# A change to a kernel

A Trainium2 kernel in Tile for eight cores. Each change is traced through the code before it is run; then its result is given, and at the end why.

## The inputs

From the reference program:

~~~python
kernel_name = 'mk_hybrid_d1_jaxref_r8_18f616'
~~~

The reference program's inputs, by name, type and shape, before any split over the cores:

~~~text
L0_attn_a_x: bfloat16 [16, 256, 128]
L0_attn_a_c_attn_w: bfloat16 [384, 128]
L0_attn_a_c_attn_b: bfloat16 [384]
L0_attn_a_q2l_w: bfloat16 [32, 8]
L0_attn_a_q2l_b: bfloat16 [32]
L0_attn_a_kv2l_w: bfloat16 [32, 8]
L0_attn_a_kv2l_b: bfloat16 [32]
L0_attn_a_l2o_w: bfloat16 [8, 32]
L0_attn_a_l2o_b: bfloat16 [8]
L0_attn_a_wqk_w: bfloat16 [32, 32]
L0_attn_a_wqk_b: bfloat16 [32]
L0_attn_a_cproj_w: bfloat16 [128, 128]
L0_attn_a_cproj_b: bfloat16 [128]
L0_attn_b_Wq: bfloat16 [128, 128]
L0_attn_b_bq: bfloat16 [128]
L0_attn_b_Wk: bfloat16 [128, 128]
L0_attn_b_bk: bfloat16 [128]
L0_attn_b_Wv: bfloat16 [128, 128]
L0_attn_b_bv: bfloat16 [128]
L0_attn_b_Wo: bfloat16 [128, 128]
L0_attn_b_bo: bfloat16 [128]
L0_ffn_gate_w: bfloat16 [128, 8]
L0_ffn_gate_b: bfloat16 [8]
L0_ffn_w1: bfloat16 [8, 128, 512]
L0_ffn_b1: bfloat16 [8, 512]
L0_ffn_w2: bfloat16 [8, 512, 128]
L0_ffn_b2: bfloat16 [8, 128]
~~~

## The kernel

This version passes the check below.

~~~python
import numpy as np
import ml_dtypes
from contextlib import ExitStack
import concourse.tile as tile
from concourse import mybir
BF = mybir.dt.bfloat16
F32 = mybir.dt.float32
ALU = mybir.AluOpType
ACTF = mybir.ActivationFunctionType
AX = mybir.AxisListType
ET = mybir.EngineType
NB = 2
T = 256
EPS = 1e-5
def input_shard_spec():
    return {"L0_attn_a_x": (("core_a", "core_b", "hbm"), None, None)}
def _consts():
    L = 32
    inv = 1.0 / 10000.0 ** (np.arange(0, L, 2, dtype=np.float32) / L)
    fr = np.outer(np.arange(T, dtype=np.float32), inv)
    cos = np.repeat(np.cos(fr), 2, axis=-1).T
    sin = np.repeat(np.sin(fr), 2, axis=-1).T
    hd = np.arange(128)
    P = np.zeros((32, 32), np.float32)
    for i in range(16):
        P[2 * i, 2 * i + 1] = -1
        P[2 * i + 1, 2 * i] = 1
    ip = np.zeros((128, 64), np.float32)
    ip[:32, :32] = np.eye(32)
    ip[:32, 32:] = P.T
    a = [("ident", np.eye(128)),
         ("m16", (hd[:, None] // 8 == np.arange(16)[None, :]).astype(np.float32)),
         ("m4", (hd[:, None] // 32 == np.arange(4)[None, :]).astype(np.float32)),
         ("ip", ip)]
    d = [("tri", np.triu(np.ones((128, 128))))]
    c = [("m16x", np.kron(np.eye(16), np.ones((8, 32)))), ("m4x", np.kron(np.eye(4), np.ones((32, 32))))]
    b = [("cos", np.tile(cos, (4, 1))), ("sin", np.tile(sin, (4, 1)))] + d
    res = []
    for grp in (a, b, c):
        offs, o = {}, 0
        for k, v in grp:
            offs[k] = (o, v.shape[1])
            o += v.shape[1]
        res.append((np.concatenate([v for _, v in grp], axis=1).astype(ml_dtypes.bfloat16), offs))
    return res
SAFE = 1e25
LAT = {"V": 130, "A": 210, "P": 200, "G": 120}
BUFS = {"big": 2, "sm": 3, "ya": 1}
VPEN = 1500
UPP = 0.5
EXP = 5
ATT = 0
POOL0 = ("sm|big", "sm")
POOL1 = ("sm|big", "sm|big")
TICK, PHASE = 3413.0, 1699.0
class Merge:
    def __init__(self):
        self.free = {k: 0.0 for k in LAT}
        self.ev = {}
        self.live = []
        self.slots = {k: [] for k in BUFS}
        self.last = None
        self.table = None
        self.cols = {}
        self.weight = 1.0
    def restart(self, keep):
        self.free = {k: 0.0 for k in LAT}
        for k in set(self.ev) - set(keep):
            del self.ev[k]
        for k in keep:
            self.ev[k] = 0
        self.slots = {k: [] for k in BUFS}
        self.table, self.cols = None, {}
    def spawn(self, gen, prio=0, lag=0):
        rq = next(gen, None)
        if rq is not None:
            self.live.append([prio, gen, rq, lag])
    def pe_time(self, s, d):
        while d > 0:
            i = int((s - PHASE) // TICK)
            hot = self.cols.get(i - 1, 0) >= 3060
            streak = hot and self.cols.get(i - 2, 0) >= 3060
            rate = 1.0 if not hot else 1.625 if streak else 2.0
            end = PHASE + (i + 1) * TICK
            n = min(d, (end - s) * rate)
            self.cols[i] = self.cols.get(i, 0) + n * 1.2 * self.weight
            d -= n
            s += n / rate
        return s
    def rel(self, slot, t):
        self.slots[slot[0]][slot[1]] = t
    def run(self):
        while self.live:
            best = None
            for t in self.live:
                rq = t[2]
                if rq[0] == "ev":
                    if rq[1] not in self.ev:
                        continue
                    cand = (-1e9, t[0], t, None, 0)
                else:
                    r = rq[2]
                    pool = None
                    if len(rq) > 3 and rq[3]:
                        opts = []
                        for pool in rq[3].split("|"):
                            sl = self.slots[pool]
                            i = len(sl) - BUFS[pool]
                            v = 0 if i < 0 else sl[i]
                            if v is not None:
                                opts.append((max(r, v), len(opts), pool))
                        if not opts:
                            continue
                        r, _, pool = min(opts)
                    cand = None
                    for eng, d, pen in rq[1] if rq[0] == "*" else ((rq[0], rq[1], 0),):
                        st = max(self.free[eng], r)
                        if len(rq) > 4 and self.table not in (None, rq[4]):
                            st += 1283
                        if cand is None or st + d + pen < cand[0][0]:
                            cand = ((st + d + pen, st), eng, d)
                    (_, st), eng, d = cand
                    cand = (st + t[3], t[0] - (UPP if pool == "big" else 0), t, (eng, d, pool), st)
                if best is None or cand[:2] < best[:2]:
                    best = cand
            assert best is not None, [(t[1].__qualname__, t[2]) for t in self.live]
            _, _, t, pick, st = best
            rq = t[2]
            if pick is None:
                val = self.ev[rq[1]]
            else:
                eng, d, pool = pick
                self.chosen = eng
                e = st + d
                if eng == "P":
                    self.weight = getattr(d, "w", 1.0)
                    e = self.pe_time(st, d)
                self.free[eng] = e
                val = e + LAT[eng]
                if len(rq) > 4:
                    self.table = rq[4]
                if pool:
                    self.last = (pool, len(self.slots[pool]))
                    self.slots[pool].append(None)
            try:
                t[2] = t[1].send(val)
            except StopIteration:
                self.live.remove(t)
class Weighted(float):
    def __new__(cls, v, w):
        self = super().__new__(cls, v)
        self.w = w
        return self
def kernel(tc, ins, outs):
    nc = tc.nc
    V, S, G, PE, SP = nc.vector, nc.scalar, nc.gpsimd, nc.tensor, nc.sync
    out = outs[0]
    x_in = ins["L0_attn_a_x"]
    A = lambda n: ins["L0_attn_a_" + n]
    Bn = lambda n: ins["L0_attn_b_" + n]
    Fn = lambda n: ins["L0_ffn_" + n]
    (blob_a, offs_a), (blob_b, offs_b), (blob_c, offs_c) = _consts()
    ca_dram = nc.inline_tensor(blob_a, name="const_a")
    cb_dram = nc.inline_tensor(blob_b, name="const_b")
    cc_dram = nc.inline_tensor(blob_c, name="const_c")
    zero_dram = nc.inline_tensor(np.zeros((1, 8, 512), ml_dtypes.bfloat16), name="const_z")
    with ExitStack() as es:
        es.enter_context(nc.allow_low_precision("bf16 operands"))
        es.enter_context(nc.allow_non_contiguous_dma("weights"))
        wp = es.enter_context(tc.sbuf_pool(name="wp", bufs=1))
        ap_ = es.enter_context(tc.sbuf_pool(name="act", bufs=2))
        a1 = es.enter_context(tc.sbuf_pool(name="act1", bufs=1))
        hp = es.enter_context(tc.sbuf_pool(name="hp", bufs=10))
        big = es.enter_context(tc.psum_pool(name="big", bufs=BUFS["big"]))
        sm = es.enter_context(tc.psum_pool(name="sm", bufs=BUFS["sm"]))
        yap = es.enter_context(tc.psum_pool(name="yap", bufs=1))
        ya_bank = yap.tile([128, 512], F32, name="ya_bank")
        M = Merge()
        ev = M.ev
        csa = wp.tile([128, blob_a.shape[1]], BF, name="csa")
        csb = wp.tile([128, blob_b.shape[1]], BF, name="csb")
        csc = wp.tile([128, blob_c.shape[1]], BF, name="csc")
        def C(n, parts=128):
            t, offs = (csa, offs_a) if n in offs_a else (csb, offs_b) if n in offs_b else (csc, offs_c)
            o, w = offs[n]
            return t[0:parts, o:o + w]
        def psum(pool, shape, nm, dt=F32):
            return (big if pool == "big" else sm).tile(shape, dt, tag=pool, name=nm)
        x0 = [wp.tile([128, 2, 128], BF, name=f"x0_{b}") for b in range(NB)]
        cw = wp.tile([128, 3, 128], BF, name="cw")
        q2l = wp.tile([32, 8], BF, name="q2l")
        kv2l = wp.tile([32, 8], BF, name="kv2l")
        wqk = wp.tile([32, 32], BF, name="wqk")
        l2oT = wp.tile([32, 8], BF, name="l2oT")
        cb = wp.tile([128, 3], BF, name="cb")
        wqkb = wp.tile([128, 1], BF, name="wqkb")
        kvb = wp.tile([32, 1], BF, name="kvb")
        lob = wp.tile([1, 8], BF, name="lob")
        lrow = wp.tile([128, 4, 32], BF, name="lrow")
        cpw = wp.tile([128, 128], BF, name="cpw")
        cpb = wp.tile([128, 128], BF, name="cpb")
        bob = wp.tile([128, 128], BF, name="bob")
        bw = wp.tile([128, 4, 128], BF, name="bw")
        bb = wp.tile([128, 3], BF, name="bb")
        w1r = wp.tile([128, 8, 512], BF, name="w1r")
        w1z = wp.tile([128, 8, 512], BF, name="w1z")
        gwr = wp.tile([128, 8], BF, name="gwr")
        gwz = wp.tile([128, 8], BF, name="gwz")
        w2 = wp.tile([128, 8, 4, 128], BF, name="w2")
        b2p = wp.tile([128, 128], BF, name="b2p")
        nhalf = wp.tile([128, 2], F32, name="nhalf")
        topv = [wp.tile([128, 2, 8], F32, name=f"topv{b}") for b in range(NB)]
        xn = [wp.tile([128, 2, 128], BF, name=f"xn{b}") for b in range(NB)]
        rT = [wp.tile([128, 2, 128], BF, name=f"rT{b}") for b in range(NB)]
        va_t = [[wp.tile([128, 2, 16, 9], BF, name=f"va{l}{b}") for b in range(NB)] for l in range(2)]
        wbp = [wp.tile([128, 16, 32], BF, name=f"wb{j}") for j in range(2)]
        xv = lambda b: x_in[b].rearrange("(p t) c -> p t c", t=2)
        r1 = lambda a: a.rearrange("(a n) -> a n", a=1)
        V.memset(lrow[:], 0.0)
        for b in range(NB):
            V.memset(xn[b][:, :, 0:1], 1.0)
        V.memset(nhalf[:], -0.5)
        V.memset(b2p[:], 0.0)
        V.memset(gwz[0:1], 0.0)
        SP.dma_start(x0[0][:], xv(0))
        S.dma_start(cw[:], A("c_attn_w").rearrange("(j p) c -> p j c", p=128))
        G.dma_start(cb[:], A("c_attn_b").rearrange("(j p) -> p j", p=128))
        SP.dma_start(kv2l[:], A("kv2l_w")[:, :])
        S.dma_start(csa[:], ca_dram[:, :])
        G.dma_start(lrow[0:1, 1], r1(A("kv2l_b")))
        SP.dma_start(q2l[:], A("q2l_w")[:, :])
        S.dma_start(csc[:], cc_dram[:, :])
        SP.dma_start(x0[1][:], xv(1))
        S.dma_start(csb[:], cb_dram[:, :])
        SP.dma_start(lrow[0:1, 0], r1(A("q2l_b")))
        SP.dma_start(wqk[:], A("wqk_w")[:, :])
        S.dma_start(wqkb[:], A("wqk_b").rearrange("(p o) -> p o", o=1).unsqueeze(0).to_broadcast([4, 32, 1]))
        S.dma_start(l2oT[:], A("l2o_w").rearrange("o l -> l o"))
        SP.dma_start(kvb[:], A("kv2l_b").rearrange("(p o) -> p o", o=1))
        SP.dma_start(lob[:], r1(A("l2o_b")))
        SP.dma_start(cpb[:], r1(A("cproj_b")).to_broadcast([128, 128]))
        SP.dma_start(cpw[:], A("cproj_w")[:, :])
        SP.dma_start(gwr[1:128], Fn("gate_w")[1:128, :])
        SP.dma_start(gwr[0:1], r1(Fn("gate_b")))
        SP.dma_start(gwz[1:128], Fn("gate_w")[0:1, :].to_broadcast([127, 8]))
        SP.dma_start(w1r[1:128], Fn("w1")[:, 1:128].rearrange("e d f -> d e f"))
        SP.dma_start(w1r[0:1], Fn("b1").rearrange("(a e) f -> a e f", a=1))
        SP.dma_start(w1z[1:128], Fn("w1")[:, 0:1].rearrange("e d f -> d e f").to_broadcast([127, 8, 512]))
        SP.dma_start(w1z[0:1], zero_dram[:, :, :])
        for j, n in enumerate(("Wq", "Wk", "Wv", "Wo")):
            SP.dma_start(bw[:, j], Bn(n)[:, :])
        for j, n in enumerate(("bq", "bk", "bv")):
            SP.dma_start(bb[:, j:j + 1], Bn(n).rearrange("(p o) -> p o", o=1))
        SP.dma_start(b2p[0:8], Fn("b2")[:, :])
        SP.dma_start(w2[:], Fn("w2").rearrange("e (p k) d -> p e k d", k=4))
        SP.dma_start(bob[:], r1(Bn("bo")).to_broadcast([128, 128]))
        W = {}
        flat = lambda t: t.rearrange("p a b -> p (a b)")
        def prep_a():
            def tl(src, shape, nm):
                d = wp.tile([32] + shape, BF, name=nm)
                V.tensor_copy(d[:], src.unsqueeze(1).to_broadcast([32] + shape))
                return d[:].rearrange("p h d -> p (h d)")
            reps = wp.tile([128, 96], BF, name="reps")
            def replicate(src, r, lo, hi, ip, nm):
                f = yield "V", 100, r
                t = tl(src, [16, 8], nm)
                f = yield "P", 70, max(f, 4100), "sm"
                slot = M.last
                ps = psum("sm", [128, 96], nm + "_ps")
                PE.matmul(ps[:, lo:hi], lhsT=t, rhs=ip, start=True, stop=True)
                f = yield "V", 140, f
                V.tensor_copy(reps[:, lo:hi], ps[:, lo:hi])
                M.rel(slot, f)
                return t, f
            tk, f1 = yield from replicate(kv2l[:], 3200, 32, 96, C("ip", 32), "tk")
            def bd(src, w, nm, mask, n, f):
                d = wp.tile([128, n, w], BF, name=nm)
                dense = mask.endswith("x")
                f = yield "V", 65 + (0.55 if dense else 1.05) * n * w, f
                m = C(mask).rearrange("p (n w) -> p n w", w=w) if dense else C(mask).unsqueeze(2).to_broadcast([128, n, w])
                V.tensor_tensor(d[:], src.unsqueeze(1).to_broadcast([128, n, w]), m, op=ALU.mult)
                W[nm] = d
                return f
            def fold(j, bdn, lr, w, nm, f):
                n = 16 * w
                f = yield "P", 2 * n * 0.83, f, "sm"
                slot = M.last
                ps = psum("sm", [128, 512], nm + "_ps")
                PE.matmul(ps[:, 0:n], lhsT=C("ident"), rhs=lrow[:, lr, 0:w].unsqueeze(1).to_broadcast([128, 16, w]), start=True, stop=False)
                PE.matmul(ps[:, 0:n], lhsT=W["cwc"][:, j], rhs=flat(W[bdn][:]), start=False, stop=True)
                d = wp.tile([128, n], BF, name=nm)
                f = yield "A", 51 + 0.83 * n, f
                S.copy(d[:], ps[:, 0:n])
                M.rel(slot, f)
                W[nm] = d
                ev[nm] = f
            def rest(f1, fc, fg):
                wqp = wp.tile([32, 16, 2], BF, name="wqp")
                w3 = wqk[:].rearrange("p (i two) -> p i two", two=2)
                f = yield "G", 300, 6000
                G.tensor_copy(wqp[:, :, 0:1], w3[:, :, 1:2])
                G.tensor_scalar_mul(wqp[:, :, 1:2], w3[:, :, 0:1], -1.0)
                f = yield "V", 300, f
                t4 = tl(wqk[:], [4, 32], "wqk4")
                t4p = tl(wqp[:].rearrange("p i two -> p (i two)"), [4, 32], "wqp4")
                wqkbc = wp.tile([128, 1], F32, name="wqkbc")
                V.tensor_copy(wqkbc[:], wqkb[:])
                W["wqkbc"] = wqkbc
                f = yield "P", 400, f, "sm"
                slot = M.last
                rep = psum("sm", [128, 512], "rep2")
                W["rep2"] = wp.tile([128, 64], BF, name="reps2")
                PE.matmul(rep[:, 0:32], lhsT=t4, rhs=C("ip", 32)[:, 0:32], start=True, stop=True)
                PE.matmul(rep[:, 32:64], lhsT=t4p, rhs=C("ip", 32)[:, 0:32], start=True, stop=True)
                PE.matmul(rep[:, 64:72], lhsT=tk, rhs=l2oT[:], start=True, stop=True)
                PE.matmul(rep[0:1, 80:88], lhsT=kvb[:], rhs=l2oT[:], start=True, stop=True)
                reps2 = W["rep2"]
                f1 = yield "V", 100, f
                V.tensor_copy(reps2[:], rep[:, 0:64])
                f2 = yield from bd(reps2[:, 0:32], 32, "bdw", "m4x", 4, f1)
                f2 = yield from bd(reps2[:, 32:64], 32, "bdwp", "m4x", 4, f1)
                ev["wqk"] = f2
                f2 = yield from bd(rep[:, 64:72], 8, "bdv", "m16", 16, f)
                f = yield "V", 70, f
                V.tensor_tensor(lrow[0:1, 3, 0:8], rep[0:1, 80:88], lob[:], op=ALU.add)
                M.rel(slot, f)
                yield from fold(2, "bdv", 3, 8, "wva", max(f2, fc, f))
            kb2 = lrow[0:1, 1].rearrange("a (i two) -> a i two", two=2)
            lr2 = lrow[0:1, 2].rearrange("a (i two) -> a i two", two=2)
            cwc = wp.tile([128, 3, 128], BF, name="cwc")
            W["cwc"] = cwc
            def centre(j, n):
                G.tensor_tensor(cwc[:, j:j + n], cw[:, j:j + n], cw[:, j:j + n, 0:1].to_broadcast([128, n, 128]), op=ALU.subtract)
                G.tensor_copy(cwc[:, j:j + n, 0], cb[:, j:j + n])
            fc = yield "G", 480, 3900
            centre(1, 1)
            fq = yield "G", 480, 4800
            centre(0, 1)
            fg = yield "G", 350, 4800
            G.tensor_scalar_mul(lr2[:, :, 0:1], kb2[:, :, 1:2], -1.0)
            G.tensor_copy(lr2[:, :, 1:2], kb2[:, :, 0:1])
            fv = yield "G", 480, 4800
            centre(2, 1)
            M.spawn(rest(f1, fv, fg), 0.5)
            f2 = yield from bd(reps[:, 32:64], 32, "bdk", "m16x", 16, f1)
            M.spawn(fold(1, "bdk", 1, 32, "wkl", max(f2, fc)), 0)
            _, f1 = yield from replicate(q2l[:], 4200, 0, 32, C("ip", 32)[:, 0:32], "tq")
            f2 = yield from bd(reps[:, 0:32], 32, "bdq", "m16x", 16, f1)
            M.spawn(fold(0, "bdq", 0, 32, "wql", max(f2, fq)), 0.1)
            f2 = yield from bd(reps[:, 64:96], 32, "bdkp", "m16x", 16, f1)
            M.spawn(fold(1, "bdkp", 2, 32, "wkp", max(f2, fc, fg)), 0.2)
        def prep_cp():
            yield "ev", "wva"
            f = yield "P", 110, 9000, "sm"
            slot = M.last
            ps = psum("sm", [128, 128], "cpT_ps", BF)
            PE.transpose(ps[:], cpw[:], C("ident"))
            d = wp.tile([128, 128], BF, name="cpT")
            f = yield "*", (("A", 160, 0), ("V", 140, 0)), f
            if M.chosen == "A":
                S.copy(d[:], ps[:])
            else:
                V.tensor_copy(d[:], ps[:])
            M.rel(slot, f)
            W["cpT"] = d
            ev["cpT"] = f
            x0b = [wp.tile([128, 2, 128], F32, name=f"x0b{b}") for b in range(NB)]
            for b in range(NB):
                f = yield "G", 620, 9000
                G.tensor_tensor(x0b[b][:], x0[b][:], cpb[:].unsqueeze(1).to_broadcast([128, 2, 128]), op=ALU.add)
            W["x0b"] = x0b
            ev["x0b"] = f
        def small():
            for l in range(2):
                for b in range(NB):
                    yield "G", 150, 6500
                    G.memset(va_t[l][b][:, :, :, 8:9], 1.0)
            ev["va1"] = 0
            for b in range(NB):
                yield "G", 300, 7000
                G.memset(rT[b][:], 0.0)
                G.memset(topv[b][:], 3e38)
            for j in range(2):
                yield "G", 500, 8000
                G.memset(wbp[j][:], 0.0)
            ev["zeros"] = 0
        def prep_w1():
            yield "ev", "wqk"
            gf = wp.tile([128, 8], F32, name="gf")
            gw = wp.tile([128, 2, 8], BF, name="gw")
            f = 10000
            for i in range(3):
                f = yield "V", 75, f
                if i == 0:
                    V.tensor_tensor(gf[:], gwr[:], gwz[:], op=ALU.subtract)
                elif i == 1:
                    V.tensor_copy(gw[:, 0], gf[:])
                else:
                    V.tensor_tensor(gw[:, 1], gf[:], gw[:, 0], op=ALU.subtract)
            w1 = wp.tile([128, 8, 512], BF, name="w1")
            fm = f
            for e in range(8):
                f = yield "*", (("V", 335, 0), ("G", 1105, 0)), 15000
                (V if M.chosen == "V" else G).tensor_tensor(w1[:, e], w1r[:, e], w1z[:, e], op=ALU.subtract)
                fm = max(f, fm)
            W["w1"], W["gw"] = w1[:].rearrange("p e (q k) -> p e k q", k=4), gw
            ev["w1"] = fm
        def prep_b():
            yield "ev", "q011"
            yield "ev", "zeros"
            d = wp.tile([128, 3, 128], BF, name="bw_c")
            f = yield "V", 470, 18000
            V.tensor_tensor(d[:], bw[:, 0:3], bw[:, 0:3, 0:1].to_broadcast([128, 3, 128]), op=ALU.subtract)
            V.tensor_copy(d[:, :, 0], bb[:])
            for j in range(4):
                f1 = yield "P", 110, f, "sm"
                slot = M.last
                ps = psum("sm", [128, 128], "bT_ps", BF)
                PE.transpose(ps[:], d[:, j] if j < 3 else bw[:, 3], C("ident"))
                f1 = yield "V", 140, f1
                if j < 2:
                    V.tensor_copy(wbp[j][:, :, 0:8], ps[:].rearrange("p (h d) -> p h d", d=8))
                    W["wqb" if j == 0 else "wkb"] = flat(wbp[j][:])
                else:
                    o_ = wp.tile([128, 128], BF, name=f"bT{j}")
                    V.tensor_copy(o_[:], ps[:])
                    W["wvb" if j == 2 else "woT"] = o_
                M.rel(slot, f1)
            ev["wb"] = f1
        def layernorm(b, x, r, natural):
            st = ap_.tile([128, 2, 6], F32, name=f"st{b}")
            mv = ap_.tile([128, 2, 2], F32, name=f"mv{b}")
            rs = ap_.tile([128, 2], F32, name=f"rs{b}")
            n = xn[b]
            f = yield "V", 404, r
            for t in range(2):
                V.bn_stats(st[:, t], x[:, t])
            f = yield "V", 150, f
            for t in range(2):
                V.bn_aggr(mv[:, t], st[:, t])
            f = yield "V", 70, f
            V.tensor_scalar(rs[:], mv[:, :, 1], EPS, None, op0=ALU.add)
            f = yield "G", 680, f
            G.tensor_tensor(rs[:], rs[:], nhalf[:], op=ALU.pow)
            for t in range(2):
                f = yield "V", 230, f if t == 0 else 0
                V.tensor_scalar(n[:, t, 1:128], x[:, t, 1:128], mv[:, t, 0:1], rs[:, t:t + 1], op0=ALU.subtract, op1=ALU.mult)
            f = yield "P", 220, f, "sm"
            slot = M.last
            ps = psum("sm", [128, 2, 128], "xT_ps", BF)
            for t in range(2):
                PE.transpose(ps[:, t], n[:, t], C("ident"))
            xT = ap_.tile([128, 256], BF, name=f"xT{b}")
            f = yield "V", 330 if natural else 200, f
            if natural:
                V.tensor_copy(xT[:].rearrange("c (p t) -> c t p", t=2), ps[:])
            else:
                V.tensor_copy(xT[:], ps[:].rearrange("p t c -> p (t c)"))
            M.rel(slot, f)
            return xT, f
        def v_proj(l, b, xT, wv, f, key):
            yield "ev", "va1"
            f = yield "P", 220, f, "sm"
            slot = M.last
            ps = psum("sm", [128, 2, 128], "v_ps")
            for t in range(2):
                PE.matmul(ps[:, t], lhsT=xT[:, t * 128:(t + 1) * 128], rhs=wv[:], start=True, stop=True)
            va = va_t[l][b]
            f = yield "V", 332, f
            V.tensor_copy(va[:, :, :, 0:8], ps[:].rearrange("p t (h d) -> p t h d", d=8))
            M.rel(slot, f)
            ev[key] = f
        def proj(w, g2, xT, f, pool="sm"):
            f = yield "P", 430, f, pool
            slot = M.last
            ps = psum(slot[0], [128, 2, 256], "pj")
            for i in range(2):
                g = 2 * g2 + i
                PE.matmul(ps[:, i], lhsT=w[:, g * 128:(g + 1) * 128], rhs=xT[:], start=True, stop=True)
            return ps, slot, f
        cosb = C("cos").unsqueeze(1).to_broadcast([128, 2, 256])
        sinb = C("sin").unsqueeze(1).to_broadcast([128, 2, 256])
        def rope(w, tabs, names, b, g2, xT, f):
            ps, slot, f = yield from proj(w, g2, xT, f, POOL0[b])
            mul, left = 602, 602 * len(tabs)
            f0 = yield "*", (("A", 478, 222), ("V", 602, 0)), f
            d = [ap_.tile([128, 2, 256], BF, name=f"{n}{b}") for n in names]
            i = 0
            src = ps
            if M.chosen == "A":
                mul = 335
                src = ap_.tile([128, 2, 256], BF, name=f"p{names[0]}{b}")
                S.copy(src[:], ps[:])
                M.rel(slot, f0)
                f = f0
            else:
                V.tensor_tensor(d[0][:], src[:], tabs[0], op=ALU.mult)
                i = 1
            for j in range(i, len(tabs)):
                f0 = yield "V", mul, f
                V.tensor_tensor(d[j][:], src[:], tabs[j], op=ALU.mult)
            if mul == 602:
                M.rel(slot, f0)
            return d, f0
        def evac(dst, ps, slot, f, bias=None):
            f = yield "*", (("A", 480 if bias is None else 570, 0), ("V", 600 if bias is None else 660, 0)), f
            if M.chosen == "A":
                if bias is None:
                    S.copy(dst, ps[:])
                else:
                    S.activation(dst, ps[:], ACTF.Identity, bias=bias)
            elif bias is None:
                V.tensor_copy(dst, ps[:])
            else:
                V.tensor_scalar(dst, ps[:], bias, None, op0=ALU.add)
            M.rel(slot, f)
            return f
        def q_a(b, g2, xT, f0, qT):
            fw = yield "ev", "wql"
            (qc, qs), f = yield from rope(W["wql"], (cosb, sinb), ("qc", "qs"), b, g2, xT, max(f0, fw))
            fw = yield "ev", "wqk"
            f = yield "P", 860, max(f, fw), POOL0[b]
            slot = M.last
            pf = psum(slot[0], [128, 2, 256], "pf")
            PE.matmul(flat(pf[:]), lhsT=flat(W["bdw"][:]), rhs=flat(qc[:]), start=True, stop=False)
            PE.matmul(flat(pf[:]), lhsT=flat(W["bdwp"][:]), rhs=flat(qs[:]), start=False, stop=True)
            f = yield from evac(qT[:, 2 * g2:2 * g2 + 2], pf, slot, f, W["wqkbc"][:])
            ev[f"q0{b}{g2}"] = f
        def k_a(b, g2, xT, f0, kT):
            fw = yield "ev", "wkl"
            (kc,), f1 = yield from rope(W["wkl"], (cosb,), ("kc",), b, g2, xT, max(f0, fw))
            fw = yield "ev", "wkp"
            (ks,), f2 = yield from rope(W["wkp"], (sinb,), ("ks",), b, g2, xT, max(f0, fw))
            f = yield "*", (("V", 335, 0), ("G", 1105, 0)), max(f1, f2)
            (V if M.chosen == "V" else G).tensor_tensor(kT[:, 2 * g2:2 * g2 + 2], kc[:], ks[:], op=ALU.add)
            ev[f"k0{b}{g2}"] = f
        def qk_b(b, g2, w, xT, f0, dst, key):
            ps, slot, f = yield from proj(W[w], g2, xT, f0, POOL1[b])
            f = yield from evac(dst[:, 2 * g2:2 * g2 + 2], ps, slot, f)
            ev[f"{key}1{b}{g2}"] = f
        scr = wp.tile([1, 2], F32, name="scr")
        V.memset(scr[:], 0.0)
        def preload(key, func, table):
            if all(f"{key}{b_}" in ev for b_ in range(NB)):
                S.activation(scr[:, 0:1], scr[:, 1:2], func)
                M.free["A"] += 1283 + 95
                M.table = table
        def attention(l, b, qT, kT, scale, prio):
            va = va_t[l][b]
            Ps, left = {}, [6]
            safe = mode["safe"]
            negm = ap_.tile([128, 256], BF, name=f"negm{b}") if safe else None
            def row_max():
                f = yield from gate([0, 1])
                mx = ap_.tile([128, 2, 4, 4], F32, name=f"smx{b}")
                mr = ap_.tile([128, 2, 4, 32], BF, name=f"smr{b}")
                V.memset(mr[:], 0.0)
                for t in range(2):
                    n = 128 * (t + 1)
                    for half in range(2):
                        for pr in range(2):
                            f = yield "P", 540, f, "big"
                            slot = M.last
                            ps = psum("big", [128, 2, 2, 256], "s_ps")
                            for gi in range(2):
                                for ri in range(2):
                                    g, r = 2 * half + gi, 2 * pr + ri
                                    PE.matmul(ps[:, ri, gi, 0:n], lhsT=qT[32 * r:32 * r + 32, g, 128 * t:128 * t + 128],
                                              rhs=kT[32 * r:32 * r + 32, g, 0:n], start=True, stop=True)
                            f = yield "V", 1100, f
                            for ri in range(2):
                                V.tensor_tensor(ps[:, ri, :, n - 128:n], ps[:, ri, :, n - 128:n],
                                                smask[:].unsqueeze(1).to_broadcast([128, 2, 128]), op=ALU.min)
                                V.tensor_reduce(mx[:, t, 2 * half:2 * half + 2, 2 * pr + ri], ps[:, ri, :, 0:n], axis=AX.X, op=ALU.max)
                            M.rel(slot, f)
                    f = yield "V", 100, f
                    V.tensor_scalar(mr[:, t, :, 0:16], mx[:, t].rearrange("p g r -> p (g r)").unsqueeze(1).to_broadcast([128, 4, 16]),
                                    -1.0, None, op0=ALU.mult)
                f = yield "P", 220, f, "sm"
                slot = M.last
                ps = psum("sm", [128, 2, 128], "mT_ps", BF)
                for t in range(2):
                    PE.transpose(ps[:, t], mr[:, t].rearrange("p r h -> p (r h)"), C("ident"))
                f = yield "V", 200, f
                V.tensor_copy(negm[:], ps[:].rearrange("p t q -> p (t q)"))
                M.rel(slot, f)
                ev[f"negm{l}{b}"] = f
            def shift(o, g, r, lo):
                if safe:
                    c = 32 * r + 4 * g + r
                    PE.matmul(o, lhsT=C("ident")[32 * r:32 * r + 16, c:c + 1].to_broadcast([16, 128]),
                              rhs=negm[32 * r:32 * r + 16, lo:256], start=False, stop=True)
            def exp_select(ps, slot, p, f, masked, n, gdur, key):
                f = yield "A", 904, f, None, "exp"
                S.activation(p[:], ps[:], ACTF.Exp, scale=scale)
                M.rel(slot, f)
                left[0] -= 1
                if left[0] == 0:
                    ev[f"exp{l}{b}"] = f
                    preload(f"exp{l}", ACTF.Gelu, "gelu")
                f = yield "*", (("G", gdur, 0), ("V", 600 if n == 4 else 335, 1e9 if safe else VPEN)), f
                if M.chosen == "G":
                    G.affine_select(masked, masked, pattern=[[0, 2], [0, n], [1, 128]],
                                    compare_op=ALU.is_ge, fill=0.0, base=0, channel_multiplier=-1)
                else:
                    V.tensor_tensor(masked, masked, C("tri").unsqueeze(1).unsqueeze(1).to_broadcast([128, 2, n, 128]), op=ALU.mult)
                ev[key] = f
            def gate(halves):
                f = 0
                for h in halves:
                    f = max(f, (yield "ev", f"q{l}{b}{h}"), (yield "ev", f"k{l}{b}{h}"))
                if l == 1:
                    for bb_ in range(NB):
                        f = max(f, (yield "ev", f"gelu0{bb_}") - 900)
                return f
            def gate_exp(halves):
                f = yield from gate(halves)
                if safe:
                    f = max(f, (yield "ev", f"negm{l}{b}"))
                return f
            def p0(half, pr):
                f = yield from gate_exp([half])
                f = yield "P", Weighted(540, 0.4), f, "big"
                slot = M.last
                ps = psum("big", [128, 2, 2, 256], "s_ps")
                for gi in range(2):
                    for ri in range(2):
                        g, r = 2 * half + gi, 2 * pr + ri
                        PE.matmul(ps[:, ri, gi], lhsT=kT[32 * r:32 * r + 32, g, 0:128],
                                  rhs=qT[32 * r:32 * r + 32, g, :], start=True, stop=not safe)
                        shift(ps[:, ri, gi], g, r, 0)
                p = a1.tile([128, 2, 2, 256], BF, name=f"P0_{b}{half}{pr}")
                Ps[half, pr] = p
                yield from exp_select(ps, slot, p, f, p[:, :, :, 0:128], 2, 580, f"P{l}{b}{half}{pr}")
            def p1(pr):
                f = yield from gate_exp([0, 1])
                f = yield "P", Weighted(540, 0.4), f, "big"
                slot = M.last
                ps = psum("big", [128, 2, 4, 128], "s_ps")
                for g in range(4):
                    for ri in range(2):
                        r = 2 * pr + ri
                        PE.matmul(ps[:, ri, g], lhsT=kT[32 * r:32 * r + 32, g, 128:256],
                                  rhs=qT[32 * r:32 * r + 32, g, 128:256], start=True, stop=not safe)
                        shift(ps[:, ri, g], g, r, 128)
                p = a1.tile([128, 2, 4, 128], BF, name=f"P1_{b}{pr}")
                Ps[pr] = p
                yield from exp_select(ps, slot, p, f, p[:], 4, 1030, f"P{l}{b}{pr}")
            def av(half, pr, ya):
                f = max((yield "ev", f"P{l}{b}{half}{pr}"), (yield "ev", f"P{l}{b}{pr}"))
                f = yield "P", Weighted(400, 0.1), f
                for gi in range(2):
                    for ri in range(2):
                        g = 2 * half + gi
                        h = g * 4 + 2 * pr + ri
                        a, c = Ps[half, pr][:, ri, gi], Ps[pr][:, ri, g]
                        PE.matmul(ya[:, 0, h], lhsT=a[:, 0:128], rhs=va[:, 0, h], start=True, stop=True)
                        PE.matmul(ya[:, 1, h], lhsT=a[:, 128:256], rhs=va[:, 0, h], start=True, stop=False)
                        PE.matmul(ya[:, 1, h], lhsT=c, rhs=va[:, 1, h], start=False, stop=True)
                return f
            if safe:
                M.spawn(row_max(), prio, lag[b])
            M.spawn(p0(0, 0), prio, lag[b])
            M.spawn(p0(0, 1), prio + 0.01, lag[b])
            M.spawn(p1(0), prio + 0.02, lag[b])
            M.spawn(p1(1), prio + 0.03, lag[b])
            M.spawn(p0(1, 0), prio + 0.04, lag[b])
            M.spawn(p0(1, 1), prio + 0.05, lag[b])
            yield "ev", f"v{l}{b}"
            f = max((yield "ev", f"P{l}{b}00"), (yield "ev", f"P{l}{b}0"))
            yield "P", 20, f, "ya"
            slot = M.last
            ya = ya_bank[:, 0:288].rearrange("p (t h d) -> p t h d", t=2, h=16)
            for half, pr in ((0, 0), (0, 1), (1, 0), (1, 1)):
                f = yield from av(half, pr, ya)
            rc = rca[:, 2 * l + b]
            yn = ap_.tile([128, 2, 16, 8], BF, name=f"yn{b}")
            f = yield "V", 265, f
            V.reciprocal(rc, ya[:, :, :, 8])
            ev[f"rc{l}{b}"] = f
            f = yield "V", 335, f
            V.tensor_tensor(yn[:], ya[:, :, :, 0:8], rc.unsqueeze(3).to_broadcast([128, 2, 16, 8]), op=ALU.mult)
            M.rel(slot, f)
            f = yield "P", 220, f, "sm"
            slot = M.last
            yp = psum("sm", [128, 2, 128], "yp", BF)
            for t in range(2):
                PE.transpose(yp[:, t], yn[:, t].rearrange("p h d -> p (h d)"), C("ident"))
            yT = ap_.tile([128, 256], BF, name=f"yT{b}")
            f = yield "V", 200, f
            V.tensor_copy(yT[:], yp[:].rearrange("p t c -> p (t c)"))
            M.rel(slot, f)
            return yT, f
        def out_proj(yT, wT, x, nm, f):
            f = yield "P", 220, f, "sm"
            slot = M.last
            ps = psum("sm", [128, 2, 128], "o_ps")
            yv = yT[:].rearrange("c (p t) -> c t p", t=2)
            for t in range(2):
                PE.matmul(ps[:, t], lhsT=yv[:, t], rhs=wT[:], start=True, stop=True)
            xo = ap_.tile([128, 2, 128], F32, name=nm)
            f = yield "V", 335, f
            V.tensor_tensor(xo[:], ps[:], x[:], op=ALU.add)
            M.rel(slot, f)
            return xo, f
        def routing(l, b, xT, add, f):
            fw = yield "ev", "w1"
            f = yield "P", 120, max(f, fw), "sm"
            slot = M.last
            ps = psum("sm", [128, 2, 8], "lg_ps")
            for t in range(2):
                for i in range(2):
                    PE.matmul(ps[:, t], lhsT=xT[:, t * 128:(t + 1) * 128], rhs=W["gw"][:, i], start=i == 0, stop=i == 1)
            lg, mx, z, r1, r = [ap_.tile([128, 2, 8], F32, name=f"{n}{b}") for n in ("lg", "mx", "z", "r1", "r")]
            d, th, w2_ = [ap_.tile([128, 2, 1], F32, name=f"{n}{b}") for n in ("d", "th", "w2_")]
            rb = ap_.tile([128, 2, 8], BF, name=f"rb{b}")
            bc = lambda t: t.to_broadcast([128, 2, 8])
            f = yield "V", 80, f
            V.tensor_copy(lg[:], ps[:])
            M.rel(slot, f)
            f = yield "V", 150, f
            for t in range(2):
                V.max(mx[:, t], lg[:, t])
            f = yield "V", 300, f
            V.tensor_sub(d[:], mx[:, :, 0:1], mx[:, :, 1:2])
            V.tensor_copy(topv[b][:, :, 0:2], mx[:, :, 0:2])
            V.tensor_tensor(r1[:], lg[:], bc(mx[:, :, 0:1]), op=ALU.is_ge)
            for t in range(2):
                V.match_replace(z[:, t], topv[b][:, t], lg[:, t], -3e38)
            fa = yield "A", 100, f
            S.activation(th[:], d[:], ACTF.Tanh, scale=0.5)
            f = yield "V", 230, fa
            V.tensor_tensor(r[:], lg[:], z[:], op=ALU.not_equal)
            V.tensor_scalar(w2_[:], th[:], -0.5, 0.5, op0=ALU.mult, op1=ALU.add)
            V.tensor_tensor(r1[:], r1[:], bc(th[:]), op=ALU.mult)
            f = yield "V", 80, f
            V.tensor_tensor(r1[:], r1[:], bc(w2_[:]), op=ALU.add)
            f = yield "V", 80, f
            V.tensor_tensor(r[:], r[:], r1[:], op=ALU.mult)
            ev[f"r{l}{b}"] = f
            W["r", l, b] = r
            f = yield "V", 70, f
            V.tensor_copy(rb[:], r[:])
            f = yield "P", 220, f, "sm"
            slot = M.last
            ps = psum("sm", [8, 2, 128], "rT_ps", BF)
            for t in range(2):
                PE.transpose(ps[:, t], rb[:, t], C("ident"))
            yield "ev", "zeros"
            f = yield "V", 200, f
            V.tensor_copy(rT[b][0:8], ps[:])
            M.rel(slot, f)
            f = yield "P", 220, f, "sm"
            slot = M.last
            ps = psum("sm", [128, 2, 128], "b2_ps")
            for t in range(2):
                PE.matmul(ps[:, t], lhsT=rT[b][:, t], rhs=b2p[:], start=True, stop=True)
            for t in range(2):
                f2 = yield "V", 200, f
                add(t, ps[:, t], None, f2)
            M.rel(slot, f2)
        def ffn(l, b, xT, fx, x, nm, prio):
            acc = ap_.tile([128, 2, 128], F32, name=nm)
            last = l == 1
            fin = mode["fin"][b][:, 0:256].rearrange("p (t c) -> p t c", t=2) if last else acc
            left, gl, facc, base = [9, 9], [8], [0, 0], [x, x]
            def add(t, y, r, f):
                left[t] -= 1
                o = (fin if left[t] == 0 else acc)[:, t]
                if r is None:
                    V.tensor_tensor(o, y, base[t][:, t], op=ALU.add)
                else:
                    V.scalar_tensor_tensor(o, y, r, base[t][:, t], op0=ALU.mult, op1=ALU.add)
                base[t] = acc
                facc[t] = max(f, facc[t])
                if max(left) == 0:
                    ev[f"ffn{l}{b}"] = max(facc)
                    if last and b == NB - 1:
                        ev["stop"] = 0
            M.spawn(routing(l, b, xT, add, fx), prio - 0.1, lag[b])
            def expert(e):
                f = yield "ev", "w1"
                for b_ in range(NB):
                    f = max(f, (yield "ev", f"exp{l}{b_}") - 900)
                f = yield "P", 860, max(f, fx), "big"
                slot = M.last
                ps = psum("big", [128, 4, 256], "h_ps")
                for c in range(4):
                    PE.matmul(ps[:, c], lhsT=W["w1"][:, e, c], rhs=xT[:], start=True, stop=True)
                h = hp.tile([128, 4, 256], BF, name="h")
                f = yield "A", 904, f, None, "gelu"
                S.activation(h[:], ps[:], ACTF.Gelu)
                M.rel(slot, f)
                ev[f"gelu_started{l}"] = f
                gl[0] -= 1
                if gl[0] == 0:
                    ev[f"gelu{l}{b}"] = f
                    if l == 0:
                        preload("gelu0", ACTF.Exp, "exp")
                fr = yield "ev", f"r{l}{b}"
                f = yield "P", 860, f, "sm"
                slot = M.last
                y2 = psum("sm", [128, 2, 128], "y2")
                for t in range(2):
                    for c in range(4):
                        PE.matmul(y2[:, t], lhsT=h[:, c, t * 128:(t + 1) * 128], rhs=w2[:, e, c], start=c == 0, stop=c == 3)
                r = W["r", l, b]
                for t in range(2):
                    f2 = yield "V", 265, max(f, fr, facc[t])
                    add(t, y2[:, t], r[:, t, e:e + 1], f2)
                M.rel(slot, f2)
            for e in range(8):
                M.spawn(expert(e), EXP + prio + 0.01 * e)
            f = yield "ev", f"ffn{l}{b}"
            return fin, f
        lag = [0, 0]
        rca = wp.tile([128, 4, 2, 16], F32, name="rca")
        width = [258, 256]
        mode = {"safe": False}
        for nm in ("fin", "safe_fin"):
            mode[nm] = [wp.tile([128, width[b]], BF, name=f"{nm}{b}") for b in range(NB)]
        for nm in ("every", "safe_every"):
            mode[nm] = [wp.tile([128, 8, width[b]], BF, name=f"{nm}{b}") for b in range(NB)]
        one = wp.tile([128, 1], BF, name="one")
        G.memset(one[:], 1.0)
        for b in range(NB):
            G.memset(mode["safe_fin"][b][:], 0.0)
        def denominators():
            f = 0
            for l in range(2):
                for b in range(NB):
                    f = max(f, (yield "ev", f"rc{l}{b}"))
            r_ = rca[:].rearrange("p a t h -> p (a t h)")
            ok, ok2 = [wp.tile([128, 128], F32, name=n) for n in ("ok", "ok2")]
            f = yield "V", 140, f + 3000
            V.tensor_scalar(ok[:], r_, SAFE, None, op0=ALU.is_le)
            f = yield "V", 200, f
            V.scalar_tensor_tensor(ok2[:], r_, 1 / SAFE, ok[:], op0=ALU.is_ge, op1=ALU.mult)
            f = yield "V", 200, f
            V.tensor_reduce(mode["fin"][0][:, 256:257], ok2[:], axis=AX.X, op=ALU.min)
            V.memset(mode["fin"][0][:, 257:258], 0.0)
            ev["ok"] = f
        def verdict():
            ps = psum("sm", [1, 8], "ok_ps")
            PE.matmul(ps[:], lhsT=one[:], rhs=mode["every"][0][:, :, 256], start=True, stop=True)
            least = wp.tile([1, 1], mybir.dt.int32, name="least")
            V.tensor_reduce(least[:], ps[:], axis=AX.X, op=ALU.min)
            return nc.values_load(least[:], min_val=0, max_val=128)
        def batch(b):
            pr = 1 + b
            f = 3300 if b == 0 else 4800
            xT, f = yield from layernorm(b, x0[b], f, True)
            qT = a1.tile([128, 4, 256], BF, name=f"qT{b}")
            kT = a1.tile([128, 4, 256], BF, name=f"kT{b}")
            for g2 in range(2):
                M.spawn(q_a(b, g2, xT, f, qT), pr + 0.1 * g2, lag[b])
                M.spawn(k_a(b, g2, xT, f, kT), pr + 0.1 * g2 + 0.05, lag[b])
            fw = yield "ev", "wva"
            M.spawn(v_proj(0, b, xT, W["wva"], max(f, fw), f"v0{b}"), pr + 0.3, lag[b])
            yT, f = yield from attention(0, b, qT, kT, 32 ** -0.5, pr + ATT)
            fw = max((yield "ev", "cpT"), (yield "ev", "x0b"))
            x1, f = yield from out_proj(yT, W["cpT"], W["x0b"][b], f"x1{b}", max(f, fw))
            xT, f = yield from layernorm(b, x1, f, False)
            x2, f2 = yield from ffn(0, b, xT, f, x1, f"x2{b}", pr)
            xT, f = yield from layernorm(b, x2, f2, True)
            qT = a1.tile([128, 4, 256], BF, name=f"qT{b}")
            kT = a1.tile([128, 4, 256], BF, name=f"kT{b}")
            fw = yield "ev", "wb"
            f = max(f, fw)
            for g2 in range(2):
                M.spawn(qk_b(b, g2, "wqb", xT, f, qT, "q"), pr + 0.1 * g2, lag[b])
                M.spawn(qk_b(b, g2, "wkb", xT, f, kT, "k"), pr + 0.1 * g2 + 0.05, lag[b])
            M.spawn(v_proj(1, b, xT, W["wvb"], f, f"v1{b}"), pr + 0.3, lag[b])
            x2b = ap_.tile([128, 2, 128], F32, name=f"x2b{b}")
            f2 = yield "G", 620, f2
            G.tensor_tensor(x2b[:], x2[:], bob[:].unsqueeze(1).to_broadcast([128, 2, 128]), op=ALU.add)
            yT, f = yield from attention(1, b, qT, kT, 8 ** -0.5, pr + ATT)
            x3, f = yield from out_proj(yT, W["woT"], x2b, f"x3{b}", max(f, f2))
            xT, f = yield from layernorm(b, x3, f, False)
            fin, f = yield from ffn(1, b, xT, f, x3, f"x4{b}", pr)
            if b == 0 and not mode["safe"]:
                f = max(f, (yield "ev", "ok"))
            every = mode["every"][b]
            yield "G", 600, f
            with tc.collective(replica_groups=[list(range(8))], shared_outs=[every[:]], sems=1) as cc:
                (recv,) = cc.sems
                cc.remote_dma_broadcast_einops(every[:], mode["fin"][b][:], remote_sem=recv, repeat="R p f -> S p R f")
                cc.wait_inc(recv, 16, acquire=[every[:]])
            of = out.rearrange("(r b) (p t) c -> b p r (t c)", b=2, t=2)
            if b == 0:
                SP.dma_start(of[b], every[:, :, 0:256])
            else:
                SP.dma_start(of[b][:, 0:4], every[:, 0:4])
                S.dma_start(of[b][:, 4:8], every[:, 4:8])
        def warm():
            wt = wp.tile([128, 256], BF, name="wt")
            V.memset(wt[:], 0.0)
            ps = ya_bank[:, 288:512]
            r = 500
            while "stop" not in ev:
                f = yield "P", 187, r, "ya"
                M.rel(M.last, f - LAT["P"])
                PE.matmul(ps, lhsT=wt[:, 0:128], rhs=wt[:, 0:224], start=True, stop=True)
                r = f - LAT["P"]
                i = int((r - PHASE) // TICK)
                if M.cols.get(i, 0) > 6000:
                    r = PHASE + (i + 1) * TICK
        M.spawn(warm(), 5, 150)
        M.spawn(prep_a(), 0)
        M.spawn(batch(0), 1)
        M.spawn(batch(1), 2, lag[1])
        M.spawn(small(), 3, 300)
        M.spawn(prep_cp(), 0.9)
        M.spawn(prep_w1(), 3.5, 100)
        M.spawn(prep_b(), 0.95)
        M.spawn(denominators(), 4, 300)
        with tc.manual_schedule(engines={ET.PE, ET.Activation, ET.DVE, ET.Pool}):
            M.run()
            in_range = verdict()
            with tc.If(in_range < 128, preferred_fallthrough_block=False):
                smask = wp.tile([128, 128], F32, name="smask")
                G.memset(smask[:], 3e38)
                G.affine_select(smask[:], smask[:], pattern=[[-1, 128]], compare_op=ALU.is_ge, fill=-3e38, base=0, channel_multiplier=1)
                mode.update(safe=True, fin=mode["safe_fin"], every=mode["safe_every"])
                M.restart(["wql", "wqk", "wkl", "wkp", "wva", "cpT", "x0b", "w1", "wb", "va1", "zeros"])
                for b in range(NB):
                    M.spawn(batch(b), 1 + b)
                M.run()
~~~

## The check

Each version is built for the chip and then run in the instruction-level simulator with its race detector on. The run must end, and the outputs must be finite and agree with the reference within bounds. A version can fail by a data race, a semaphore race, a deadlock, NaN or inf, wrong values, a read of memory that it has not written, or a refusal by the build. The simulator fills memory that was never written with NaN and refuses most reads of bytes that still belong to an earlier tile. Tile gives a tile its slot at its first write; tiles of one tag take their slots in the order in which the code first writes them, while other ready work may be reordered; a deadlock over slots is found when the kernel is built.

## Change 1, to the kernel above

~~~diff
--- before.py
+++ after.py
@@ -44,6 +44,7 @@
         res.append((np.concatenate([v for _, v in grp], axis=1).astype(ml_dtypes.bfloat16), offs))
     return res
 SAFE = 1e25
+BUMP = 95.0
 LAT = {"V": 130, "A": 210, "P": 200, "G": 120}
 BUFS = {"big": 2, "sm": 3, "ya": 1}
 VPEN = 1500
@@ -539,6 +540,8 @@
             ps, slot, f = yield from proj(W[w], g2, xT, f0, POOL1[b])
             f = yield from evac(dst[:, 2 * g2:2 * g2 + 2], ps, slot, f)
             ev[f"{key}1{b}{g2}"] = f
+        bump = wp.tile([128, 1], F32, name="bump")
+        V.memset(bump[:], BUMP)
         scr = wp.tile([1, 2], F32, name="scr")
         V.memset(scr[:], 0.0)
         def preload(key, func, table):
@@ -593,7 +596,7 @@
                               rhs=negm[32 * r:32 * r + 16, lo:256], start=False, stop=True)
             def exp_select(ps, slot, p, f, masked, n, gdur, key):
                 f = yield "A", 904, f, None, "exp"
-                S.activation(p[:], ps[:], ACTF.Exp, scale=scale)
+                S.activation(p[:], ps[:], ACTF.Exp, scale=scale, bias=0.0 if safe else bump[:])
                 M.rel(slot, f)
                 left[0] -= 1
                 if left[0] == 0:
~~~

### Trace

1. The diff, hunk by hunk.
   - Hunk 1 adds the Python constant `BUMP = 95.0`.
   - Hunk 2 adds a `wp` tile `bump` of [128, 1] F32 (4 bytes per partition before padding) and `V.memset(bump[:], BUMP)`.
   - Hunk 3 gives the exponential in `exp_select` the operand `bias=0.0 if safe else bump[:]`. It reads PSUM tile `ps` and writes `p`, BF. No tag, bank, semaphore or index changes.

2. Is `bump` written before it is read, and legal? `V.memset(bump[:], BUMP)` stands in the kernel body, and `M.run()` comes later, so the write precedes every exponential in the code. Tile orders ScalarE's read after it. The tile comes from `wp`, has its own name, and nothing rewrites it. The Trainium skill's ScalarE page allows a [128, 1] per-partition pointer as bias. The exponential covers 128 partitions, as `bump` does. This closes; the growth in space is small.

3. Which value of `safe` holds in each pass? `safe = mode["safe"]` is read when `attention` begins. The first `M.run()` has `mode = {"safe": False}`, so all 24 exponentials there (6 per attention, two layers, two batches) take `bump[:]`. The second, inside `tc.If(in_range < 128, ...)`, follows `mode.update(safe=True, ...)` and takes 0.0.

4. What does the first exponential compute? The ScalarE page gives `func(scale * in + bias)`. In layer 0, `scale` is 32 ** -0.5, so p = exp(s + 95), where s is the scaled score. The fp32 maximum is about 3.4e38, whose logarithm is about 88.7; bf16 has the same exponent range. exp(95) is about 1.8e41. A score at zero therefore gives +Inf, and only s below about -6.3 stays finite. With scores from layer-normalised inputs, such a shift of every score is not to be expected. `p0(0, 0)` is the first such writer and leaves Inf in `P0_000` or its batch-1 counterpart.

5. Does the mask or normalisation remove it? `affine_select` fills only positions with key above query. The diagonal and everything below it keep Inf. If VectorE is chosen, the `tri` product makes Inf * 0 = NaN in masked places. In `av`, the matmul multiplies Inf by `va`; column 8 is 1.0, so the denominator is Inf. `V.reciprocal(rc, ya[:, :, :, 8])` gives 0, and `ya[:, :, :, 0:8]` times `rc` is Inf * 0 = NaN. Mixed signs of value can make NaN already in PSUM.

6. How far does it travel? `yn` goes through the transpose and `out_proj` into `x1`, then layernorm, routing, the experts and layer 1. All rows carrying NaN end in `fin`, and `every` and `out` are written from it in the first pass.

7. Does the guard catch the range? `denominators` tests `r_ <= 1e25` and `r_ >= 1e-25`. For rc = 0 the second gives 0, and comparisons with a NaN rc give 0 too. The minimum is 0, column 256 of `fin` is 0, the matmul with `one` sums to 0 where those rows fail, and `in_range < 128` takes the branch. So the fallback runs.

8. Would the fallback repair the output? `row_max` forms the causal maximum, `shift` adds its negative through the one-hot column c = 32r + 4g + r, and the bias is 0.0. `va` columns 0:8, `rca`, `qT`, `kT` and the `ya` groups are rewritten, with `start=True` on each group's first matmul. `va` column 8, `xn` column 0, `rT` rows 8 and up and `x0b` keep their good values. `safe_fin` and `safe_every` are separate tiles. No printed line leaves NaN behind in the final output, so the suspicion of a wrong final value closes here.

9. Does the repair meet the check? The outputs may end finite, but Inf and NaN have already been made by executed instructions in the first pass. Choosing 60 as the bias would have left exp near 1e26, finite yet outside `SAFE`; 95 instead passes the fp32 limit itself. The fallback is entered only after `verdict`, long after `exp_select` wrote Inf. Whether the run stops at a non-finite intermediate is not shown in the kernel; the failure class in question does cover values on the way.

10. Other places: the event and slot requests are unchanged, so no new deadlock over slots arises, and no second writer of `bump` gives a race. Forecast: the first failure is Inf from the layer-0 exponential, followed by NaN in the normalisation. The remaining chance of a pass is that only the repaired final output is judged.

Verdict before the run: it produces NaN or inf (chance of passing: 27 in 100).

### Result

The version produced NaN or inf.

~~~text
concourse.bass_interp.WorkerFailure: Worker process crashed during simulation: 1 (exit code 1), 2 (exit code 1), 3 (exit code 1), 4 (exit code 1), 5 (exit code 1), 6 (exit code 1), 7 (exit code 1), 8 (exit code 1)
Worker 1 raised bass_rust.NonfiniteError: dt.float32@s_ps_446_set:[[1024, 128], [1, 1024]]_acted has 130798 nonfinite elements, 99.79095458984375%
(The other workers' errors are in this exception's `raised`, and on stderr.)
~~~

## Why change 1 failed

Another version passed the same check. Against the failing version:

~~~diff
--- before.py
+++ after.py
@@ -43,8 +43,7 @@
             o += v.shape[1]
         res.append((np.concatenate([v for _, v in grp], axis=1).astype(ml_dtypes.bfloat16), offs))
     return res
-SAFE = 1e25
-BUMP = 95.0
+GUESS, SAFE = (1.0, -68.0), 2.0
 LAT = {"V": 130, "A": 210, "P": 200, "G": 120}
 BUFS = {"big": 2, "sm": 3, "ya": 1}
 VPEN = 1500
@@ -385,6 +384,7 @@
             for j in range(2):
                 yield "G", 500, 8000
                 G.memset(wbp[j][:], 0.0)
+                G.memset(wbp[j][0:1, :, 8:9], GUESS[j])
             ev["zeros"] = 0
         def prep_w1():
             yield "ev", "wqk"
@@ -540,8 +540,6 @@
             ps, slot, f = yield from proj(W[w], g2, xT, f0, POOL1[b])
             f = yield from evac(dst[:, 2 * g2:2 * g2 + 2], ps, slot, f)
             ev[f"{key}1{b}{g2}"] = f
-        bump = wp.tile([128, 1], F32, name="bump")
-        V.memset(bump[:], BUMP)
         scr = wp.tile([1, 2], F32, name="scr")
         V.memset(scr[:], 0.0)
         def preload(key, func, table):
@@ -596,7 +594,7 @@
                               rhs=negm[32 * r:32 * r + 16, lo:256], start=False, stop=True)
             def exp_select(ps, slot, p, f, masked, n, gdur, key):
                 f = yield "A", 904, f, None, "exp"
-                S.activation(p[:], ps[:], ACTF.Exp, scale=scale, bias=0.0 if safe else bump[:])
+                S.activation(p[:], ps[:], ACTF.Exp, scale=scale)
                 M.rel(slot, f)
                 left[0] -= 1
                 if left[0] == 0:
~~~

The fault is `bias=0.0 if safe else bump[:]` with `BUMP = 95.0`. In the first `M.run()`, `safe` is false, so every exponential of `exp_select` computes exp(scale * score + 95). The fp32 maximum is about 3.4e38, whose logarithm is about 88.7, so any scaled score above about -6.3 overflows to Inf. The message names the score tile `s_ps` after the activation, with 130798 nonfinite elements, 99.79%. That is 130798 of 131072, a whole [128, 1024] tile; 274 elements stayed finite. The simulator stopped there, before `verdict()` could choose the safe branch. The rule comes from the ScalarE page (func(scale * in + bias)), the fp32 range and the message.

The repair deletes `bump` and restores `S.activation(p[:], ps[:], ACTF.Exp, scale=scale)`. That removes the overflow at its source; the earlier passing kernel was protected by the same absent bias. The repair's `GUESS` line and the new `SAFE` alter layer 1 and the range test and are not needed against this overflow.

On a chip only the checker objects, as far as the printed code shows: an Inf denominator gives a reciprocal of 0, which fails the `1 / SAFE` test, and the safe branch recomputes the result into separate `safe_fin` and `safe_every` tiles. This is not run.

The trace in hindsight. The forecast was right. Step 4 decided it: exp(95) is about 1.8e41, above 3.4e38, and Inf appears at scores above about -6.3. The message confirms it: 130798 of 131072 elements. Recounted: 24 exponentials (6 x 2 x 2), the logarithm 88.7, exp(60) near 1e26; all hold. Step 4 rested on a guess about the size of the scores, which the result bears out. Step 9 left open whether a nonfinite intermediate stops the run; it does, at the exponential's own output. So the NaN of steps 5 and 6 and the fallback of steps 7 and 8 were never reached in this run. Step 4's `P0_000` is likely but not shown, since the message names only `s_ps_446`.

To carry over. When a constant is added inside an exponential, compare it with 88.7, the logarithm of the fp32 maximum, at ordinary scores; a later range test with a safe branch does not excuse an Inf that the checker sees when it is made.
